# A change to a kernel

A Trainium2 kernel in raw Bass for eight cores. Each change is traced through the code before it is run; then its result is given, and at the end why.

## The inputs

From the reference program:

~~~python
kernel_name = 'mk_prb_d1_jaxref_1024_c22093'
def setup_inputs(seed: int = 0):
    np.random.seed(seed)
    _w = jnp.asarray
    def _L0_attn_setup():
        import jax, jax.numpy as jnp
        import numpy as np
        BSZ, T, DM, N = (8, 4096, 1024, 64)
        LN_EPS = 1e-05
        key = jax.random.key(seed)
        ks = jax.random.split(key, 7)
        return {'x': jax.random.normal(ks[0], (BSZ, T, DM), jnp.float32), 'log_A': jax.random.normal(ks[1], (DM, N), jnp.float32) * 0.01 - 4.0, 'B_param': jax.random.normal(ks[2], (DM, N), jnp.float32) * 0.01, 'C_param': jax.random.normal(ks[3], (DM, N), jnp.float32) * 0.01, 'D_param': jnp.ones((DM,), jnp.float32), 'log_dt': jax.random.normal(ks[4], (DM,), jnp.float32) * 0.01 - 4.0, 'ln_gamma': jnp.ones((DM,), jnp.float32), 'ln_beta': jnp.zeros((DM,), jnp.float32), 'W_out': jax.random.normal(ks[5], (DM, DM), jnp.float32) / np.sqrt(DM).astype(np.float32), 'b_out': jnp.zeros((DM,), jnp.float32)}
    _L0_attn_in = _L0_attn_setup()
    def _L0_ffn_setup():
        import jax, jax.numpy as jnp
        import numpy as np
        EMB = 1024
        FF = 4 * EMB
        def _ternary(w):
            scale = jnp.maximum(jnp.mean(jnp.abs(w)), 1e-08)
            w_t = jnp.clip(jnp.round(w / scale), -1.0, 1.0)
            return w + jax.lax.stop_gradient(w_t - w)
        key = jax.random.key(seed)
        kx, k1, k2, kb1, kb2 = jax.random.split(key, 5)
        x = jax.random.normal(kx, (4, 2048, EMB), dtype=jnp.float32)
        lim1 = 1.0 / np.sqrt(EMB)
        lim2 = 1.0 / np.sqrt(FF)
        W1 = jax.random.uniform(k1, (FF, EMB), jnp.float32, -lim1, lim1)
        b1 = jax.random.uniform(kb1, (FF,), jnp.float32, -lim1, lim1)
        W2 = jax.random.uniform(k2, (EMB, FF), jnp.float32, -lim2, lim2)
        b2 = jax.random.uniform(kb2, (EMB,), jnp.float32, -lim2, lim2)
        return {'x': x, 'W1': W1, 'b1': b1, 'W2': W2, 'b2': b2}
    _L0_ffn_in = _L0_ffn_setup()
    _d = {
        "L0_attn_x": _L0_attn_in["x"],
        "L0_attn_log_A": _L0_attn_in["log_A"],
        "L0_attn_B_param": _L0_attn_in["B_param"],
        "L0_attn_C_param": _L0_attn_in["C_param"],
        "L0_attn_D_param": _L0_attn_in["D_param"],
        "L0_attn_log_dt": _L0_attn_in["log_dt"],
        "L0_attn_ln_gamma": _L0_attn_in["ln_gamma"],
        "L0_attn_ln_beta": _L0_attn_in["ln_beta"],
        "L0_attn_W_out": _L0_attn_in["W_out"],
        "L0_attn_b_out": _L0_attn_in["b_out"],
        "L0_ffn_W1": _L0_ffn_in["W1"],
        "L0_ffn_b1": _L0_ffn_in["b1"],
        "L0_ffn_W2": _L0_ffn_in["W2"],
        "L0_ffn_b2": _L0_ffn_in["b2"],
    }
    _x0 = _d["L0_attn_x"]
    _d["L0_attn_x"] = jax.random.normal(jax.random.fold_in(jax.random.key(seed), 1), (8, 2048, 1024), dtype=_x0.dtype)
    del _x0
    return _d
~~~

## The kernel

This version passes the check below. Parts that the changes do not touch are left out, as marked.

~~~python
import math
import numpy as np
from contextlib import ExitStack
import concourse.bass as bass
import concourse.mybir as mybir
from concourse.bass_utils import run_bass_kernel_spmd
F32 = mybir.dt.float32
BF16 = mybir.dt.bfloat16
FP8 = mybir.dt.float8e4
U8 = mybir.dt.uint8
U32 = mybir.dt.uint32
AF = mybir.ActivationFunctionType
ALU = mybir.AluOpType
AX = mybir.AxisListType
T, D, NS, L, M, FF = 2048, 1024, 64, 128, 16, 4096
NU = 4
KX = 5
NKX = KX + 1
PAIRS = [(k, j) for k in range(NKX) for j in range(k + 1)]
NR = len(PAIRS)
NV = NR + NKX + 1
RW = 64
LAM0 = math.exp(-8.0)
TSn = 2048.0
EPS = 1e-5
NB, BT, NF, NP = 4, 512, 32, 16
ONE8, MINUS8 = 56.0, 184.0
NRES = 7
W1_ORDER = [7, 8, 9, 0, 10, 11, 1, 12, 13, 2, 14, 3, 4, 15, 5, 6]
W1_RANK = {p: i for i, p in enumerate(W1_ORDER)}
STREAM_SLOT = {7: 2, 8: 1, 9: 0, 10: 2, 11: 1, 12: 0, 13: 1, 14: 0, 15: 0}
# ... lines 32 to 37 stand in the diff
    ii = np.arange(L, dtype=np.float64)
    dif = ii[None, :] - ii[:, None]
    mask = dif >= 0
    cP = np.zeros((128, (NU + 1) * 128), dtype=np.float64)
    for k in range(NU):
        cP[:, k * 128:(k + 1) * 128] = np.where(
# ... lines 44 to 62 left out
    for hf in range(2):
# ... lines 64 to 69 left out
def build_nc():
    nc = bass.Bass("TRN2", target_bir_lowering=False)
    def din(name, shape):
        return nc.dram_tensor(name, shape, F32, kind="ExternalInput")
    x_in = din("x", [T, D])
# ... lines 75 to 81 stand in the diff
    b2 = din("b2", [D])
    cP_in = din("cP", [128, (NU + 1) * 128])
    cQ_in = din("cQ", [128, M * NR])
    cWE_in = din("cWE", [NV, M * 128])
    cC_in = din("cC", [128, 514])
    cID_in = din("cID", [128, 128])
    out_t = nc.dram_tensor("out", [T, D], F32, kind="ExternalOutput")
# ... lines 89 to 110 left out
    w2q8 = at("w2q8", NF * 1024, FP8, a_W2Q)
# ... lines 112 to 127 left out
    woT = at("woT", 8 * 1024, BF16, a_H1)
    gm = [at(f"gm{k}", D, BF16, a_H1 + 16384 + 2048 * k) for k in range(NU + 1)]
    VTs = [at(f"VTs{i}", 512, BF16, a_H1 + 26624 + 1024 * i) for i in range(2)]
    Va = [at(f"Va{i}", 8 * RW, BF16, a_H1 + 28672 + 1024 * i) for i in range(2)]
    S = at("S", 8 * NR, F32, a_H1 + 30720)
    mst = at("mst", 8 * NR, F32, a_H1 + 31392)
    cQs = [at(f"cQsb{i}", NR, BF16, a_H1 + 32064 + 64 * i) for i in range(2)]
    gx = [at(f"gx{i}", 1024, F32, a_H2 + 4096 * i) for i in range(4)]
    yws = [at(f"yws{i}", D, F32, a_H2 + 16384 + 4096 * i) for i in range(2)]
    PF = at("PF", (NU + 1) * 128, F32, a_H2 + 28672)
    wv = [at("wv0", M * 128, BF16, a_H2 + 24576), at("wv1", M * 128, BF16, a_R)]
    PP = [at(f"PP{i}", (NU + 1) * 128, BF16, a_R + 4096 + 1280 * i) for i in range(2)]
    cQ = at("cQs", M * NR, F32, a_R + 6656)
    lA = at("lA_s", 512, F32, a_W2Q)
    lB = at("lB_s", 512, F32, a_W2Q + 2048)
    lC = at("lC_s", 512, F32, a_W2Q + 4096)
    dte = at("dte", 512, F32, a_W2Q + 6144)
    lG = at("lG", 512, F32, a_W2Q + 8192)
    wgD = at("wgD", 512, F32, a_W2Q + 10240)
    wk = [at(f"wk{k}", 512, F32, a_W2Q + 12288 + 2048 * k) for k in range(NKX)]
    wg = [at(f"wg{k}", 512, F32, a_W2Q + 24576 + 2048 * k) for k in range(NU)]
# ... lines 149 to 151 left out
    xr = [at(f"xr{i}", D, F32, a_XT + 8192 * i) for i in range(2)]
# ... lines 153 to 155 left out
    osb = [at(f"osb{i}", D, F32, a_XT + 24576 + 4096 * i) for i in range(2)]
# ... lines 157 to 160 left out
    def small(name, cols, dt=F32):
        return at(name, cols, dt, place(cols * (2 if dt == BF16 else 4)))
    cst = small("cst", 4)
    bns = small("bns", M * 12)
    mv = small("mv", 2 * M)
# ... lines 166 to 172 left out
    sb = small("sb", M)
    par = small("pars", NF + 24)
    b1s = par[:, 0:NF]
    gam8, bet8, D8 = (par[:, NF + 8 * i:NF + 8 * i + 8] for i in range(3))
    ab1 = small("ab1", NP)
    ab2 = small("ab2", NP)
# ... lines 179 to 184 stand in the diff
    pX = nc.alloc_psum_tensor("pX", [128, 1024], F32)
    pQ = nc.alloc_psum_tensor("pQ", [128, 1024], F32)
    pY = nc.alloc_psum_tensor("pY", [128, 1024], F32)
    pW = nc.alloc_psum_tensor("pW", [128, 1024], F32)
    ptile = [pX, pQ, pY, pW]
    pA = [t_[:, hf * 512:(hf + 1) * 512] for t_ in ptile for hf in range(2)]
    xbank = [pX[:, 0:512].bitcast(BF16), pX[:, 512:1024].bitcast(BF16)]
    vbank = pQ[:, 512:1024].bitcast(BF16)
    st = ExitStack()
    def sem(name):
        return st.enter_context(nc.semaphore(name))
    def bc_row(t, off, n=128, width=D):
        return bass.AP(t, off, [[0, n], [1, width]])
    with st:
        d_rows = sem("d_rows")
        d_cC = sem("d_cC")
        d_abc = sem("d_abc")
        d_x = [sem(f"d_x{i}") for i in range(4)]
        d_xl = [sem(f"d_xl{i}") for i in range(4)]
# ... lines 204 to 210 stand in the diff
        d_g2 = [sem(f"d_g2_{i}") for i in range(4)]
        d_p2 = [sem(f"d_p2_{i}") for i in range(3)]
        d_yw = [sem(f"d_yw{i}") for i in range(2)]
        d_tot = sem("d_tot")
# ... lines 215 to 218 left out
        d_out = [sem(f"d_out{i}") for i in range(2)]
        s_cst = sem("s_cst")
        s_zero = sem("s_zero")
        s_row = sem("s_row")
        s_exp = sem("s_exp")
        s_gh = sem("s_gh")
        s_w = sem("s_w")
        s_wgD = sem("s_wgD")
        s_wg = sem("s_wg")
        s_bc = sem("s_bc")
        s_gm = sem("s_gm")
        s_mom = sem("s_mom")
        s_var = sem("s_var")
# ... lines 232 to 234 left out
        s_xn = sem("s_xn")
# ... lines 236 to 240 left out
        s_vm = sem("s_vm")
        s_vtr = sem("s_vtr")
        s_vt = sem("s_vt")
# ... lines 244 to 247 left out
        s_ab1 = sem("s_ab1")
# ... lines 249 to 256 left out
        s_mm2 = sem("s_mm2")
        s_ep = sem("s_ep")
        with nc.Block() as blk:
            @blk.sync
            def _(sy):
                sy.dma_start(rows[0:2, :], rows_in.ap()).then_inc(d_rows, 16)
                for dst, o in ((lA, 0), (lB, 512), (lC, 1024)):
# ... lines 264 to 274 stand in the diff
                    elif p < NRES:
                        if p == 3:
                            sy.wait_ge(s_mom, 1)
                        sy.dma_start(kr[p - 3][:, :], src).then_inc(d_kr[p - 3], 16)
                    else:
# ... lines 280 to 288 stand in the diff
                    elif n == 1:
                        sy.wait_ge(s_xn, 16)
                    elif n == 2:
                        sy.wait_ge(d_yw[0], 16 * 8)
                        sy.wait_ge(d_yw[1], 16 * 8)
                    elif n == 3:
                        sy.wait_ge(s_ssm, M)
                    else:
                        sy.wait_ge(s_q1, NRES + n - 4 + 1)
                    sy.dma_start(g2[n % 4][:, :],
                                 w1_in.ap()[NRES + n, :, :]).then_inc(d_g2[n % 4], 16)
                def load_w2_sum(i):
                    if i < 4:
                        sy.wait_ge(s_q1, 3 + i + 1)
                    else:
                        sy.wait_ge(s_ab2, i - 3)
                    sy.dma_start(kr[i % 4][:, :],
                                 w2_in.ap()[W2_ORDER[i], :, :]).then_inc(d_kr[i % 4], 16)
                def load_w2(n):
                    if n == 0:
                        sy.wait_ge(s_mm1, NF)
                    elif n == 1:
                        sy.wait_ge(s_ssm, M)
                    elif n == 2:
                        sy.wait_ge(s_mm1, 2 * NF)
# ... lines 314 to 328 stand in the diff
                sy.wait_ge(s_tot2, 1)
                sy.dma_start(scr_t.ap(), tot[:, 1:2]).then_inc(d_tot, 16)
                sy.wait_ge(d_tot, 16)
                sy.dma_start(tb[:, :], bc_row(scr_t, 0, 128, 128)).then_inc(d_tb, 16)
                for n in range(2, NP - 3):
                    load_w2(n)
                sy.wait_ge(s_mm1, 3 * NF)
                sy.dma_start(bo_bc[:, :], bc_row(bout, 0)).then_inc(d_bias, 16)
                sy.dma_start(b2_bc[:, :], bc_row(b2, 0)).then_inc(d_bias, 16)
                def load_xy(e):
                    sl = slice(e * 128, (e + 1) * 128)
                    if e >= 2:
                        sy.wait_ge(s_ep, e - 1)
                    else:
                        sy.wait_ge(s_q2, NP)
                    sy.dma_start(xr[e % 2][:, :], x_in.ap()[sl, :]).then_inc(d_xr[e % 2], 16)
# ... lines 345 to 358 stand in the diff
                gp.memset(wv[1][:, :], 0.0)
                gp.memset(Va[0][:, :], 0.0)
                gp.memset(Va[1][:, :], 0.0).then_inc(s_zero, 1)
                gp.dma_start(cID[:, :], cID_in.ap()).then_inc(d_cid, 16)
                gp.dma_start(par[:, :], par_in.ap()).then_inc(d_par, 16)
                gp.dma_start(cQ[:, :], cQ_in.ap()).then_inc(d_par, 16)
                gp.dma_start(PF[:, :], cP_in.ap()).then_inc(d_par, 16)
# ... lines 366 to 391 stand in the diff
                ac.wait_ge(s_row, 1)
                ac.activation(dte[:, :], pY[:, 0:512], AF.Exp)
                ac.wait_ge(d_abc, 48)
                ac.activation(lA[:, :], lA[:, :], AF.Exp).then_inc(s_exp, 1)
# ... lines 396 to 405 stand in the diff
                    ac.wait_ge(s_var, g + 1)
                    ac.activation(sd.ap().unsqueeze(2)[:, 2 * g:2 * g + 2, :],
                                  mv3[:, 2 * g:2 * g + 2, 1:2], AF.Sqrt,
                                  bias=cst[:, 2:3]).then_inc(s_sq1, 1)
                def sqrt2(g):
                    ac.wait_ge(s_rs, g + 1)
                    ac.activation(sd2[:, 2 * g:2 * g + 2], y2[:, 2 * g:2 * g + 2], AF.Sqrt,
                                  bias=cst[:, 2:3]).then_inc(s_sq2, 1)
                def normalise(c):
                    ac.wait_ge(s_rs, c // 2 + 1)
                    if c >= 4:
                        ac.wait_ge(s_Q, c - 3)
                    ac.activation(xn[c % 4][:, :], gx[c % 4][:, :], AF.Identity,
                                  bias=sb[:, c:c + 1],
# ... lines 420 to 425 stand in the diff
                    ac.wait_ge(s_vtr, c + 1)
                    if c >= 2:
                        ac.wait_ge(s_ssm, c - 1)
                    ac.activation(VTs[c % 2][:, :], vbank[:, 0:512], AF.Copy,
                                  bias=0.0, scale=1.0).then_inc(s_vt, 1)
                def abs1(n):
                    p = W1_ORDER[n]
                    if p >= NRES:
                        sl = STREAM_SLOT[p]
                        ac.wait_ge(d_rw[sl], 16 * (STREAM_USE[p] + 1))
                        src = dst = rw[sl]
                    else:
                        if p < 3:
                            ac.wait_ge(d_res1[p], 16)
                            src = res1[p]
                        else:
                            ac.wait_ge(d_kr[p - 3], 16)
                            src = kr[p - 3]
                        ac.wait_ge(s_ab1, n)
                        dst = junk
                    ac.activation(dst[:, :], src[:, :], AF.Abs,
                                  accum_out=ab1[:, n:n + 1]).then_inc(s_ab1, 1)
                def yT_evict(i):
                    ac.wait_ge(s_ssm, i + 1)
                    if i >= 2:
                        ac.wait_ge(s_wout, i - 1)
                    ac.activation(yT[i % 2][:, :], pY[:, :], AF.Copy,
                                  bias=0.0, scale=1.0).then_inc(s_yTev, 1)
                def yW_evict(i):
                    ac.wait_ge(s_wout, i + 1)
                    if i >= 2:
                        ac.wait_ge(d_yw[i % 2], 16 * (i // 2))
                    ac.activation(yws[i % 2][:, :], pW[:, :], AF.Copy,
# ... lines 459 to 479 stand in the diff
                        xT_evict(c + 2)
                    if c + 1 < M:
                        VT_evict(c + 1)
                    if c + 3 < M:
# ... lines 484 to 492 stand in the diff
                        yW_evict(c - 1)
                yW_evict(M - 1)
                def gelu(b, f):
                    n = b * NF + f
                    ac.wait_ge(s_mm1, n + 1)
                    ac.activation(h[b][:, f * BT:(f + 1) * BT], pA[n % 8], AF.Gelu,
                                  bias=b1s[:, f:f + 1]).then_inc(s_gelu, 1)
                def abs2(i):
                    ac.wait_ge(d_kr[i % 4], 16 * (i // 4 + 2))
                    if i < 13:
                        dst = kr[i % 4]
                    else:
                        ac.wait_ge(s_ab2, i)
                        dst = junk
                    ac.activation(dst[:, :], kr[i % 4][:, :], AF.Abs,
                                  accum_out=ab2[:, i:i + 1]).then_inc(s_ab2, 1)
                done = 0
# ... lines 510 to 516 stand in the diff
            def _(dv):
                dv.memset(cst[:, 0:1], 0.0)
                dv.memset(cst[:, 1:2], 1.0)
                dv.memset(cst[:, 2:3], EPS)
                dv.memset(cst[:, 3:4], 0.0)
                dv.memset(onesf[:, :], 1.0)
                dv.memset(tot[:, :], 0.0).then_inc(s_cst, 1)
                mv3 = mv.ap().rearrange("p (c two) -> p c two", two=2)
                def stats(c):
                    if c < 4:
                        dv.wait_ge(d_x[c], 16)
                    else:
# ... lines 529 to 541 stand in the diff
                    dv.reciprocal(rstd[:, cs], sd[:, cs])
                    dv.drain()
                    dv.tensor_tensor(vt1.ap().unsqueeze(2)[:, cs, :], mv3[:, cs, 1:2],
                                     rstd.ap().unsqueeze(2)[:, cs, :], ALU.mult)
                    dv.scalar_tensor_tensor(sb.ap().unsqueeze(2)[:, cs, :], mv3[:, cs, 0:1], -1.0,
                                            rstd.ap().unsqueeze(2)[:, cs, :],
                                            ALU.mult, ALU.mult)
                    dv.drain()
                    dv.tensor_tensor(y2[:, cs], vt1[:, cs], rstd[:, cs],
                                     ALU.mult).then_inc(s_rs, 1)
                    dv.tensor_scalar(sa[:, cs], rstd[:, cs], 1.0, None, ALU.add)
                def finish_pair2(g):
                    cs = slice(2 * g, 2 * g + 2)
                    dv.wait_ge(s_sq2, g + 1)
                    dv.reciprocal(rstd2[:, cs], sd2[:, cs])
                    dv.drain()
                def power(k):
                    dv.tensor_tensor(wk[k][:, :], wk[k - 1][:, :], lG[:, :],
                                     ALU.mult).then_inc(s_w, 1)
                def times_gamma(k):
                    dv.tensor_tensor(wg[k][:, :], wk[k][:, :], gh[:, :],
                                     ALU.mult).then_inc(s_wg, 1)
                dv.wait_ge(s_exp, 1)
# ... lines 565 to 624 stand in the diff
                                     ALU.mult).then_inc(s_u, 1)
                def make_V(c):
                    dv.wait_ge(s_Q, c)
                    if c == 1:
                        dv.tensor_copy(S3[:, :, :], q3).then_inc(s_S, 1)
                    else:
                        dv.tensor_tensor(S3[:, :, :], S3[:, :, :], q3, ALU.add).then_inc(s_S, 1)
                    dv.drain()
                    if c >= 2:
                        dv.wait_ge(s_vtr, c - 1)
# ... lines 635 to 640 stand in the diff
                        finish_pair(c // 2 + 2)
                    if c + 1 < M:
                        make_V(c + 1)
# ... lines 644 to 648 left out
                def set_threshold(src, o):
                    dv.tensor_scalar(thr[:, o:o + 1], src, 1.0 / (FF * D), 1e-8,
                                     ALU.mult, ALU.max)
                    dv.drain()
                    dv.tensor_scalar(thr[:, o + 1:o + 2], thr[:, o:o + 1], 0.5, None, ALU.mult)
                    dv.tensor_scalar(thr[:, o + 2:o + 3], thr[:, o:o + 1], -0.5, None, ALU.mult)
                    dv.drain()
                def quant(src, dst8, dstw, p, o, done):
                    cs = slice(p * 2048, (p + 1) * 2048)
# ... lines 658 to 662 left out
                    dv.drain()
                    dv.tensor_tensor(dstw[:, ws], dstw[:, ws], mbw[p % 2],
                                     ALU.bitwise_or).then_inc(done, 1)
                dv.wait_ge(s_ab1, NP)
                dv.tensor_reduce(tot[:, 0:1], ab1[:, :], AX.X, ALU.add).then_inc(s_tot1, 1)
# ... lines 668 to 679 left out
                dv.wait_ge(s_ab2, NP)
                dv.tensor_reduce(tot[:, 1:2], ab2[:, :], AX.X, ALU.add).then_inc(s_tot2, 1)
                dv.wait_ge(d_tb, 16)
                dv.tensor_reduce(tot[:, 2:3], tb[:, :], AX.X, ALU.add)
                dv.drain()
# ... lines 685 to 695 left out
                dv.drain()
                for e in range(M):
# ... lines 698 to 700 left out
                    dv.scalar_tensor_tensor(xr[i][:, :], xr[i][:, :], sa[:, e:e + 1],
                                            yr[i][:, :], ALU.mult, ALU.add)
                    dv.drain()
                    dv.scalar_tensor_tensor(xr[i][:, :], bo_bc[:, :], sb[:, e:e + 1],
                                            xr[i][:, :], ALU.add, ALU.add)
# ... lines 706 to 717 stand in the diff
                    for hf in range(2):
                        inst = te.matmul(ps[:, hf * 512:(hf + 1) * 512],
                                         cC[:, o + hf * 128:o + (hf + 1) * 128], src[:, :],
                                         start=True, stop=True)
                    inst.then_inc(s_bc, 1)
                def transpose_x(c):
                    te.wait_ge(s_xn, c + 1)
                    if c >= 2:
                        te.wait_ge(s_xTev, c - 1)
                    for b in range(8):
                        inst = te.transpose(xbank[c % 2][:, b * 128:(b + 1) * 128],
                                            xn[c % 4][:, b * 128:(b + 1) * 128], cID[:, :])
                    inst.then_inc(s_T, 1)
                def chunk_Q(c):
                    te.wait_ge(s_u, c + 1)
                    if c >= 1:
                        te.wait_ge(s_S, c)
                    for b in range(8):
                        inst = te.matmul(pQ[:, b * NR:(b + 1) * NR],
                                         xn[c % 4][:, b * 128:(b + 1) * 128], cQs[c % 2][:, :],
                                         start=True, stop=True)
                    inst.then_inc(s_Q, 1)
                def transpose_V(c):
                    te.wait_ge(s_vm, c + 1)
                    if c >= 1:
                        te.wait_ge(s_vt, c)
                    for i in range(4):
# ... lines 745 to 820 stand in the diff
                te.wait_ge(s_tot1, 1)
                te.matmul(pQ[:, 0:1], onesf[:, :], tot[:, 0:1],
                          start=True, stop=True).then_inc(s_sc, 1)
                wout(M - 1)
                def mm1(b, f):
# ... lines 826 to 830 left out
                    if n == 3:
                        te.wait_ge(s_vt, M)
# ... lines 833 to 839 left out
                    for k in range(8):
                        inst = te.matmul(pA[n % 8],
                                         w1q8[:, f * 1024 + k * 128:f * 1024 + (k + 1) * 128],
                                         x3[:, k, :, :], start=(k == 0), stop=(k == 7))
                    inst.then_inc(s_mm1, 1)
# ... lines 845 to 862 stand in the diff
                    for f in range(NF):
                        mm1(b, f)
                for b in range(NB):
                    mm2(b)
    return nc
def kernel(**inputs):
# ... lines 869 to 878 left out
    shared = {
# ... lines 880 to 882 left out
        "rows": np.ascontiguousarray(np.concatenate(
            [f["L0_attn_log_dt"].reshape(2, 512), f["L0_attn_ln_gamma"].reshape(2, 512),
             f["L0_attn_D_param"].reshape(2, 512), sel], axis=1)),
# ... lines 886 to 892 stand in the diff
            .reshape(NP, 128, 2048)),
        "w2": np.ascontiguousarray(
            f["L0_ffn_W2"].T.reshape(NP, 2, 128, D).transpose(0, 2, 1, 3).reshape(NP, 128, 2048)),
# ... lines 896 to 906 left out
~~~

## The check

Each version is built for the chip and then run in the instruction-level simulator with its race detector on. The run must end, and the outputs must be finite and agree with the reference within bounds. A version can fail by a data race, a semaphore race, a deadlock, NaN or inf, wrong values, a read of memory that it has not written, or a refusal by the build. The simulator fills memory that was never written with NaN and refuses most reads of bytes that still belong to an earlier tile.

## Change 1, to the kernel above

~~~diff
--- before.py
+++ after.py
@@ -32,6 +32,9 @@
 STREAM_PREV = {10: 7, 11: 8, 12: 9, 13: 11, 14: 12, 15: 14}
 STREAM_USE = {p: sum(1 for q in STREAM_SLOT if q < p and STREAM_SLOT[q] == STREAM_SLOT[p])
               for p in STREAM_SLOT}
+BC_ORDER = [NU] + list(range(NU))
+CUTS = [slice(0, 512), slice(512, 1024)]
+LAST_CUTS = [slice(0, 512), slice(512, 768), slice(768, 1024)]
 W2_ORDER = list(range(3, NP)) + [0, 1, 2]
 def _host_constants():
     c = {}
@@ -75,7 +78,7 @@
     abc_in = din("abc", [128, 3 * 512])
     rows_in = din("rows", [2, 3 * 512 + 128])
     par_in = din("par", [128, NF + 24])
-    wo_in = din("wo", [8, 128, D])
+    wo_in = din("wo", [4, 128, 2048])
     bout = din("bout", [D])
     w1_in = din("w1", [NP, 128, 2048])
     w2_in = din("w2", [NP, 128, 2048])
@@ -179,6 +182,7 @@
     tot = small("tot", 4)
     thr = small("thr", 8)
     onesf = small("onesf", 128)
+    dump = small("dump", 1)
     tb = small("tb", 128)
     nc.const_aps.register(F32, 0.0, cst[:, 0:1])
     nc.const_aps.register(F32, 1.0, cst[:, 1:2])
@@ -204,7 +208,7 @@
         d_par = sem("d_par")
         d_cid = sem("d_cid")
         d_we = sem("d_we")
-        d_wo = sem("d_wo")
+        d_wo = [sem(f"d_wo{i}") for i in range(2)]
         d_res1 = [sem(f"d_res1_{i}") for i in range(3)]
         d_kr = [sem(f"d_kr{i}") for i in range(4)]
         d_rw = [sem(f"d_rw{i}") for i in range(3)]
@@ -264,11 +268,13 @@
                     sy.dma_start(dst[:, :], abc_in.ap()[:, o:o + 512]).then_inc(d_abc, 16)
                 sy.dma_start(cC[:, :], cC_in.ap()).then_inc(d_cC, 16)
                 for c in range(4):
-                    if c == 3:
-                        sy.wait_ge(d_x[1], 16)
                     sy.dma_start(gx[c][:, :],
                                  x_in.ap()[c * 128:(c + 1) * 128, :]).then_inc(d_x[c], 16)
-                for p in W1_ORDER:
+                def load_x(c):
+                    sy.wait_ge(s_xn, c - 3)
+                    sy.dma_start(gx[c % 4][:, :],
+                                 x_in.ap()[c * 128:(c + 1) * 128, :]).then_inc(d_xl[c % 4], 16)
+                def load_w1_sum(p):
                     src = w1_in.ap()[p, :, :]
                     if p < 3:
                         sy.dma_start(res1[p][:, :], src).then_inc(d_res1[p], 16)
@@ -280,9 +286,14 @@
                         sl = STREAM_SLOT[p]
                         if p in STREAM_PREV:
                             sy.wait_ge(s_ab1, W1_RANK[STREAM_PREV[p]] + 1)
-                        elif sl == 2:
-                            sy.wait_ge(d_x[2], 16)
                         sy.dma_start(rw[sl][:, :], src).then_inc(d_rw[sl], 16)
+                load_x(4)
+                load_x(5)
+                sy.wait_ge(d_wo[0], 32)
+                for n in range(NP):
+                    load_w1_sum(W1_ORDER[n])
+                    if n + 6 < M:
+                        load_x(n + 6)
                 def load_w1_again(n):
                     if n == 0:
                         sy.wait_ge(s_xn, 14)
@@ -314,15 +325,12 @@
                     else:
                         sy.wait_ge(s_q2, n + 1)
                     sy.dma_start(p2[n % 3][:, :], w2_in.ap()[3 + n, :, :]).then_inc(d_p2[n % 3], 16)
-                for n in range(4):
+                for n in range(6):
                     load_w1_again(n)
-                for i in range(4):
-                    load_w2_sum(i)
-                load_w1_again(4)
-                for n in range(5, NP - NRES):
+                for n in range(6, NP - NRES):
+                    load_w2_sum(n - 6)
                     load_w1_again(n)
-                    load_w2_sum(n - 1)
-                for i in range(NP - NRES - 1, NP):
+                for i in range(NP - NRES - 6, NP):
                     load_w2_sum(i)
                 load_w2(0)
                 load_w2(1)
@@ -345,14 +353,18 @@
                     sy.dma_start(yr[e % 2][:, :], scr_yw.ap()[sl, :]).then_inc(d_yr[e % 2], 16)
                 load_xy(0)
                 load_xy(1)
-                for e in range(M):
+                for e in range(M - 1):
                     sy.wait_ge(s_ep, e + 1)
                     sy.dma_start(out_t.ap()[e * 128:(e + 1) * 128, :],
                                  osb[e % 2][:, :]).then_inc(d_out[e % 2], 16)
                     if e + 2 < M:
                         load_xy(e + 2)
+                for i, cs in enumerate(LAST_CUTS):
+                    sy.wait_ge(s_ep, M + i)
+                    sy.dma_start(out_t.ap()[(M - 1) * 128:M * 128, cs],
+                                 osb[1][:, cs]).then_inc(d_out[1], 16)
                 sy.wait_ge(d_out[0], 16 * 8)
-                sy.wait_ge(d_out[1], 16 * 8)
+                sy.wait_ge(d_out[1], 16 * (7 + len(LAST_CUTS)))
             @blk.gpsimd
             def _(gp):
                 gp.memset(wv[0][:, :], 0.0)
@@ -366,26 +378,16 @@
                 gp.wait_ge(s_zero, 1)
                 gp.dma_start(wv[0][0:NV, :], cWE_in.ap()).then_inc(d_we, 16)
                 gp.dma_start(wv[1][RW:RW + NV, :], cWE_in.ap()).then_inc(d_we, 16)
-                gp.wait_ge(s_exp, 1)
-                for b in range(8):
-                    gp.dma_start(woT[:, b * 1024:(b + 1) * 1024],
-                                 wo_in.ap()[b, :, :]).then_inc(d_wo, 16)
-                def load_x(c):
-                    gp.wait_ge(s_xn, c - 3)
-                    gp.dma_start(gx[c % 4][:, :],
-                                 x_in.ap()[c * 128:(c + 1) * 128, :]).then_inc(d_xl[c % 4], 16)
+                gp.wait_ge(d_x[1], 16)
+                for q in range(4):
+                    gp.dma_start(woT[:, q * 2048:(q + 1) * 2048],
+                                 wo_in.ap()[q, :, :]).then_inc(d_wo[q // 2], 16)
                 def store_yw(i):
                     gp.wait_ge(s_yWev, i + 1)
                     gp.dma_start(scr_yw.ap()[i * 128:(i + 1) * 128, :],
                                  yws[i % 2][:, :]).then_inc(d_yw[i % 2], 16)
-                for c in range(4, 7):
-                    load_x(c)
-                for c in range(M):
-                    if c + 7 < M:
-                        load_x(c + 7)
-                    if c >= 1:
-                        store_yw(c - 1)
-                store_yw(M - 1)
+                for i in range(M):
+                    store_yw(i)
             @blk.scalar
             def _(ac):
                 ac.wait_ge(s_cst, 1)
@@ -396,10 +398,12 @@
                 ac.wait_ge(s_row, 2)
                 ac.activation(gh[:, :], pQ[:, 0:512], AF.Copy, bias=0.0,
                               scale=1.0).then_inc(s_gh, 1)
+                ac.activation(dump[:, :], cst[:, 0:1], AF.Sqrt, bias=cst[:, 2:3])
                 mv3 = mv.ap().rearrange("p (c two) -> p c two", two=2)
-                def gm_evict(k):
-                    ac.wait_ge(s_bc, k + 1)
-                    ps = pW if k % 2 == 0 else pY
+                def gm_evict(i):
+                    k = BC_ORDER[i]
+                    ac.wait_ge(s_bc, i + 1)
+                    ps = pW if i % 2 == 0 else pY
                     ac.activation(gm[k][:, :], ps[:, :], AF.Copy, bias=0.0,
                                   scale=1.0).then_inc(s_gm, 1)
                 def sqrt1(g):
@@ -420,6 +424,10 @@
                                   scale=rstd[:, c:c + 1]).then_inc(s_xn, 1)
                 def xT_evict(c):
                     ac.wait_ge(s_T, c + 1)
+                    if c == 8:
+                        ac.wait_ge(s_ab1, W1_RANK[10] + 1)
+                    if c == 12:
+                        ac.wait_ge(s_ab1, W1_RANK[13] + 1)
                     ac.activation(xT[:, c * 1024:(c + 1) * 1024], xbank[c % 2],
                                   AF.Copy, bias=0.0, scale=1.0).then_inc(s_xTev, 1)
                 def VT_evict(c):
@@ -459,21 +467,19 @@
                                   bias=0.0, scale=1.0).then_inc(s_yWev, 1)
                 gm_evict(0)
                 gm_evict(1)
+                gm_evict(2)
                 sqrt1(0)
-                gm_evict(2)
+                gm_evict(3)
                 normalise(0)
+                gm_evict(4)
+                sqrt2(0)
                 normalise(1)
-                gm_evict(3)
-                sqrt2(0)
-                gm_evict(4)
                 xT_evict(0)
-                xT_evict(1)
                 sqrt1(1)
                 VT_evict(0)
                 normalise(2)
+                xT_evict(1)
                 sqrt2(1)
-                abs1(0)
-                done = 1
                 for c in range(M):
                     yT_evict(c)
                     if c + 2 < M:
@@ -484,9 +490,10 @@
                         normalise(c + 3)
                     if c % 2 == 1 and c // 2 + 2 < 8:
                         sqrt2(c // 2 + 2)
-                    if done < NP:
-                        abs1(done)
-                        done += 1
+                    if 1 <= c < M - 1:
+                        abs1(c - 1)
+                    if c >= M - 2:
+                        abs1(c)
                     if c % 2 == 0 and c // 2 + 2 < 8:
                         sqrt1(c // 2 + 2)
                     if c >= 1:
@@ -510,7 +517,7 @@
                 for b in range(NB):
                     for f in range(NF):
                         gelu(b, f)
-                        if done < NP and b * NF + f == 5 + 3 * done:
+                        if done < NP and b * NF + f == 22 + 3 * done:
                             abs2(done)
                             done += 1
             @blk.vector
@@ -529,13 +536,15 @@
                         dv.wait_ge(d_xl[c % 4], 16 * (c // 4))
                     dv.bn_stats(bns[:, c * 12:c * 12 + 6], gx[c % 4][:, 0:512])
                     dv.bn_stats(bns[:, c * 12 + 6:c * 12 + 12], gx[c % 4][:, 512:1024])
+                def aggregate(g):
+                    dv.bn_aggr(mv[:, 4 * g:4 * g + 2], bns[:, 24 * g:24 * g + 12])
+                    dv.bn_aggr(mv[:, 4 * g + 2:4 * g + 4],
+                               bns[:, 24 * g + 12:24 * g + 24]).then_inc(s_var, 1)
                 def stats_pair(g):
                     stats(2 * g)
                     stats(2 * g + 1)
                     dv.drain()
-                    dv.bn_aggr(mv[:, 4 * g:4 * g + 2], bns[:, 24 * g:24 * g + 12])
-                    dv.bn_aggr(mv[:, 4 * g + 2:4 * g + 4],
-                               bns[:, 24 * g + 12:24 * g + 24]).then_inc(s_var, 1)
+                    aggregate(g)
                 def finish_pair(g):
                     cs = slice(2 * g, 2 * g + 2)
                     dv.wait_ge(s_sq1, g + 1)
@@ -565,60 +574,46 @@
                 dv.wait_ge(d_abc, 48)
                 dv.tensor_tensor(lA[:, :], lA[:, :], dte[:, :], ALU.mult)
                 dv.tensor_tensor(lB[:, :], lB[:, :], dte[:, :], ALU.mult)
-                dv.drain()
-                dv.tensor_scalar(lG[:, :], lA[:, :], LAM0, -TSn, ALU.subtract, ALU.mult)
-                dv.tensor_tensor(wk[0][:, :], lC[:, :], lB[:, :], ALU.mult).then_inc(s_w, 1)
-                dv.drain()
                 dv.wait_ge(s_gh, 1)
                 dv.wait_ge(s_row, 3)
-                times_gamma(0)
-                power(1)
                 dv.tensor_tensor(wgD[:, :], gh[:, :], pQ[:, 512:1024],
                                  ALU.mult).then_inc(s_wgD, 1)
                 dv.drain()
+                dv.tensor_tensor(wk[0][:, :], lC[:, :], lB[:, :], ALU.mult).then_inc(s_w, 1)
+                dv.tensor_scalar(lG[:, :], lA[:, :], LAM0, -TSn, ALU.subtract, ALU.mult)
+                dv.drain()
+                times_gamma(0)
+                power(1)
+                dv.drain()
                 times_gamma(1)
                 power(2)
-                stats_pair(0)
+                stats(0)
+                dv.drain()
                 times_gamma(2)
                 power(3)
+                stats(1)
                 dv.drain()
+                aggregate(0)
                 times_gamma(3)
                 power(4)
                 dv.drain()
                 power(5)
                 finish_pair(0)
-                stats_pair(1)
-                finish_pair2(0)
                 v3 = [Va[i].ap().rearrange("p (b r) -> p b r", r=RW) for i in range(2)]
                 m3 = mst.ap().rearrange("p (b r) -> p b r", r=NR)
                 S3 = S.ap().rearrange("p (b r) -> p b r", r=NR)
                 q3 = pQ[:, 0:8 * NR].rearrange("p (b r) -> p b r", r=NR)
-                dv.wait_ge(s_mom, 1)
-                dv.wait_ge(d_par, 48)
-                dv.wait_ge(s_zero, 1)
-                for k in range(NKX):
-                    r0 = k * (k + 1) // 2
-                    dv.tensor_tensor(
-                        m3[:, :, r0:r0 + k + 1],
-                        pQ[:, k * 8:k * 8 + 8].unsqueeze(2).to_broadcast([128, 8, k + 1]),
-                        gam8.unsqueeze(2).to_broadcast([128, 8, k + 1]), ALU.mult)
-                for i in range(2):
-                    dv.tensor_tensor(
-                        v3[i][:, :, NR:NR + NKX],
-                        pQ[:, 0:8 * NKX].rearrange("p (k b) -> p b k", b=8),
-                        bet8.unsqueeze(2).to_broadcast([128, 8, NKX]), ALU.mult)
-                    inst = dv.tensor_tensor(v3[i][:, :, NR + NKX:NR + NKX + 1],
-                                            D8.unsqueeze(2), bet8.unsqueeze(2), ALU.mult)
-                inst.then_inc(s_vm, 1)
-                finish_pair(1)
                 def make_u(c):
                     dv.wait_ge(s_xn, c + 1)
-                    if c == 0:
-                        dv.wait_ge(s_gm, NU + 1)
                     if c >= 2:
                         dv.wait_ge(s_ssm, c - 1)
                     for k in range(NU + 1):
+                        if c == 0:
+                            dv.wait_ge(s_gm, BC_ORDER.index(k) + 1)
                         dv.tensor_tensor(u[c % 2][k][:, :], xn[c % 4][:, :], gm[k][:, :], ALU.mult)
+                    if c == 0:
+                        finish_pair2(0)
+                        dv.wait_ge(d_par, 48)
                     dv.tensor_scalar(cQs[c % 2][:, :], cQ[:, c * NR:(c + 1) * NR],
                                      rstd2[:, c:c + 1], None, ALU.mult)
                     dv.tensor_scalar(PP[c % 2][:, :], PF[:, :], rstd2[:, c:c + 1], None,
@@ -635,6 +630,28 @@
                     dv.tensor_tensor(v3[c % 2][:, :, 0:NR], S3[:, :, :], m3[:, :, :],
                                      ALU.mult).then_inc(s_vm, 1)
                 make_u(0)
+                stats(2)
+                dv.wait_ge(s_mom, 1)
+                dv.wait_ge(d_par, 48)
+                dv.wait_ge(s_zero, 1)
+                for i in range(2):
+                    dv.tensor_tensor(
+                        v3[i][:, :, NR:NR + NKX],
+                        pQ[:, 0:8 * NKX].rearrange("p (k b) -> p b k", b=8),
+                        bet8.unsqueeze(2).to_broadcast([128, 8, NKX]), ALU.mult)
+                    dv.tensor_tensor(v3[i][:, :, NR + NKX:NR + NKX + 1],
+                                     D8.unsqueeze(2), bet8.unsqueeze(2), ALU.mult)
+                for k in range(NKX):
+                    r0 = k * (k + 1) // 2
+                    inst = dv.tensor_tensor(
+                        m3[:, :, r0:r0 + k + 1],
+                        pQ[:, k * 8:k * 8 + 8].unsqueeze(2).to_broadcast([128, 8, k + 1]),
+                        gam8.unsqueeze(2).to_broadcast([128, 8, k + 1]), ALU.mult)
+                inst.then_inc(s_vm, 1)
+                stats(3)
+                dv.drain()
+                aggregate(1)
+                finish_pair(1)
                 finish_pair2(1)
                 for c in range(M):
                     if c % 2 == 1 and c // 2 + 2 < 8:
@@ -706,12 +723,12 @@
                     dv.drain()
                     if e >= 2:
                         dv.wait_ge(d_out[i], 16 * (e // 2))
-                    dv.wait_ge(s_mm2, 2 * e + 1)
-                    dv.tensor_tensor(osb[i][:, 0:512], ptile[e % 4][:, 0:512], xr[i][:, 0:512],
-                                     ALU.add)
-                    dv.wait_ge(s_mm2, 2 * e + 2)
-                    dv.tensor_tensor(osb[i][:, 512:1024], ptile[e % 4][:, 512:1024],
-                                     xr[i][:, 512:1024], ALU.add).then_inc(s_ep, 1)
+                    for n, cs in enumerate(LAST_CUTS if e == M - 1 else CUTS):
+                        dv.wait_ge(s_mm2, 2 * e + n + 1)
+                        inst = dv.tensor_tensor(osb[i][:, cs], ptile[e % 4][:, cs], xr[i][:, cs],
+                                                ALU.add)
+                        if e == M - 1 or n == 1:
+                            inst.then_inc(s_ep, 1)
             @blk.tensor
             def _(te):
                 def bc_pair(ps, src, o):
@@ -745,76 +762,83 @@
                         inst = te.transpose(vbank[:, i * 128:(i + 1) * 128],
                                             Va[c % 2][:, i * 128:(i + 1) * 128], cID[:, :])
                     inst.then_inc(s_vtr, 1)
-                def ssm(c):
+                def ssm_local(c):
                     te.wait_ge(s_u, c + 1)
-                    te.wait_ge(s_vt, c + 1)
                     if c >= 1:
                         te.wait_ge(s_yTev, c)
                     for hb in range(2):
-                        blocks = range(4 * hb, 4 * hb + 4)
                         for k in range(NU + 1):
-                            for b in blocks:
+                            for b in range(4 * hb, 4 * hb + 4):
                                 bs = slice(b * 128, (b + 1) * 128)
                                 te.matmul(pY[:, bs], u[c % 2][k][:, bs],
                                           PP[c % 2][:, k * 128:(k + 1) * 128],
                                           start=(k == 0 and b == 4 * hb), stop=False)
-                        for b in blocks:
-                            inst = te.matmul(pY[:, b * 128:(b + 1) * 128],
-                                             VTs[c % 2][:, (b // 2) * 128:(b // 2 + 1) * 128],
-                                             wv[b % 2][:, c * 128:(c + 1) * 128],
-                                             start=False, stop=(b == 4 * hb + 3))
+                def ssm_state(c):
+                    te.wait_ge(s_vt, c + 1)
+                    for b in range(8):
+                        inst = te.matmul(pY[:, b * 128:(b + 1) * 128],
+                                         VTs[c % 2][:, (b // 2) * 128:(b // 2 + 1) * 128],
+                                         wv[b % 2][:, c * 128:(c + 1) * 128],
+                                         start=False, stop=(b % 4 == 3))
                     inst.then_inc(s_ssm, 1)
                 def wout(i):
                     te.wait_ge(s_yTev, i + 1)
                     if i >= 1:
                         te.wait_ge(s_yWev, i)
                     for hf in range(2):
+                        if i == 0:
+                            te.wait_ge(d_wo[hf], 32)
                         for b in range(8):
+                            q = hf * 4096 + b * 512
                             inst = te.matmul(pW[:, hf * 512:(hf + 1) * 512],
                                              yT[i % 2][:, b * 128:(b + 1) * 128],
-                                             woT[:, b * 1024 + hf * 512:b * 1024 + (hf + 1) * 512],
+                                             woT[:, q:q + 512],
                                              start=(b == 0), stop=(b == 7))
                     inst.then_inc(s_wout, 1)
+                def keep_warm(n):
+                    for _ in range(n):
+                        te.matmul(pX[:, 0:128], onesf[:, :], onesf[:, :], start=True, stop=True)
+                te.wait_ge(s_cst, 1)
+                keep_warm(5)
                 te.wait_ge(d_rows, 16)
                 for i, dst in enumerate((pY[:, 0:512], pQ[:, 0:512], pQ[:, 512:1024])):
                     te.matmul(dst, rows[0:2, 1536:1664], rows[0:2, i * 512:(i + 1) * 512],
                               start=True, stop=True).then_inc(s_row, 1)
+                keep_warm(6)
                 te.wait_ge(d_cC, 16)
+                te.wait_ge(s_wgD, 1)
+                bc_pair(pW, wgD, 256)
+                te.wait_ge(s_exp, 1)
                 for k in range(NU):
                     te.wait_ge(s_wg, k + 1)
-                    if k == 1:
-                        te.wait_ge(s_exp, 1)
-                    if k >= 2:
-                        te.wait_ge(s_gm, k - 1)
-                    bc_pair(pW if k % 2 == 0 else pY, wg[k], 0)
-                te.wait_ge(s_wgD, 1)
-                te.wait_ge(s_gm, NU - 1)
-                bc_pair(pW, wgD, 256)
+                    if k >= 1:
+                        te.wait_ge(s_gm, k)
+                    bc_pair(pY if k % 2 == 0 else pW, wg[k], 0)
+                te.wait_ge(d_cid, 16)
+                transpose_x(0)
                 for k in range(NKX):
                     te.wait_ge(s_w, k + 1)
                     for j in range(4):
-                        o = k * 8 + j
                         inst = te.matmul(
                             pQ[:, k * 8:k * 8 + 8].rearrange("p (h j) -> p j h", j=4)[:, j, :],
                             wk[k][:, j * 128:(j + 1) * 128], cC[:, 512:514],
                             start=True, stop=True)
                 inst.then_inc(s_mom, 1)
-                te.wait_ge(d_cid, 16)
-                transpose_x(0)
-                transpose_x(1)
-                transpose_V(0)
+                te.wait_ge(s_gm, NU + 1)
                 te.wait_ge(d_we, 32)
-                te.wait_ge(s_gm, NU + 1)
                 for c in range(M):
-                    if c + 1 < M:
+                    if c >= 1 and c + 1 < M:
                         chunk_Q(c)
-                    ssm(c)
+                    ssm_local(c)
+                    if c == 0:
+                        transpose_V(0)
+                        transpose_x(1)
+                        chunk_Q(0)
+                    ssm_state(c)
                     if c + 2 < M:
                         transpose_x(c + 2)
                     if c + 1 < M:
                         transpose_V(c + 1)
-                    if c == 1:
-                        te.wait_ge(d_wo, 16 * 8)
                     if c >= 1:
                         wout(c - 1)
                 te.wait_ge(s_S, M - 1)
@@ -845,18 +869,19 @@
                 def mm2(b):
                     for tk in range(4):
                         e = b * 4 + tk
+                        cuts = LAST_CUTS if e == M - 1 else CUTS
                         if e < 4:
                             te.wait_ge(s_gelu, 3 * NF + 24 + 2 * e + 2)
                         else:
                             te.wait_ge(s_ep, e - 3)
-                        for hf in range(2):
+                        for cs in cuts:
                             for f in range(NF):
-                                if e == 0 and hf == 0 and f % 2 == 0:
+                                if e == 0 and cs.start == 0 and f % 2 == 0:
                                     te.wait_ge(s_q2, f // 2 + 1)
                                 inst = te.matmul(
-                                    ptile[e % 4][:, hf * 512:(hf + 1) * 512],
+                                    ptile[e % 4][:, cs],
                                     h[b][:, f * BT + tk * 128:f * BT + (tk + 1) * 128],
-                                    w2q8[:, f * 1024 + hf * 512:f * 1024 + (hf + 1) * 512],
+                                    w2q8[:, f * 1024 + cs.start:f * 1024 + cs.stop],
                                     start=(f == 0), stop=(f == NF - 1))
                             inst.then_inc(s_mm2, 1)
                 for b in range(NB):
@@ -886,7 +911,9 @@
         "par": np.ascontiguousarray(np.concatenate(
             [f["L0_ffn_b1"].reshape(NF, 128).T, cols(f["L0_attn_ln_gamma"]),
              cols(f["L0_attn_ln_beta"]), cols(f["L0_attn_D_param"])], axis=1)),
-        "wo": np.ascontiguousarray(f["L0_attn_W_out"].T.reshape(8, 128, D)),
+        "wo": np.ascontiguousarray(
+            f["L0_attn_W_out"].T.reshape(2, 4, 128, 2, 512).transpose(3, 0, 2, 1, 4)
+            .reshape(4, 128, 2048)),
         "bout": f["L0_attn_b_out"],
         "w1": np.ascontiguousarray(
             f["L0_ffn_W1"].reshape(NP, 2, 128, 8, 128).transpose(0, 4, 1, 3, 2)
~~~

### Trace

1. The hunks, in order.
- Constants: BC_ORDER = [4,0,1,2,3], CUTS, LAST_CUTS (512, 256, 256 columns).
- `wo_in` becomes [4,128,2048]; `dump` is new; `d_wo` becomes two semaphores.
- Sync: waits on `d_x[1]` and `d_x[2]` go; `load_x` moves from gpsimd; `load_w1_sum` follows `d_wo[0]>=32`; W1 and W2 reloads are reordered; the last output goes out in three DMAs.
- Gpsimd: four woT DMAs after `d_x[1]`; `store_yw` loop alone.
- Scalar: dummy Sqrt, `gm_evict` by BC_ORDER, `s_ab1` waits in `xT_evict(8)` and `(12)`, `abs1` and `abs2` later.
- Vector: prologue reordered; the `s_mom` block follows `make_u(0)`; epilogue by cuts.
- Tensor: `ssm` split in two, woT index, `keep_warm` into pX, `bc_pair` order, `mm2` by cuts.
- Host: `wo` layout.

2. Does the woT layout match? W_out.T row = q*512 + bb*128 + p, column = hf*512 + j. The transpose (3,0,2,1,4) gives [hf, q, p, bb, j], so DMA number hf*2+q lands at woT offset hf*4096 + (4q+bb)*512. That equals `q = hf * 4096 + b * 512`. DMAs 0,1 raise `d_wo[0]` to 32 and hold hf=0; DMAs 2,3 hold hf=1. The waits in `wout(0)` ask for the full 32. woT lies at a_H1..+16384, below gm.

3. The `bc_pair` order. Issue 0 is wgD into pW; issues 1 to 4 are wg0→pY, wg1→pW, wg2→pY, wg3→pW. `gm_evict(i)` reads pW for even i and pY for odd i, into gm[4], gm[0], gm[1], gm[2], gm[3]. These agree. Issue k+1 reuses the tile of eviction k-1, which `s_gm >= k` covers. wg0 overwrites pY after `s_exp`, which follows the `dte` read on ScalarE. `make_u(0)` waits 2,3,4,5,1 for k=0..4, enough for each. `ssm_local(0)` follows `s_gm >= 5`.

4. pQ in the prologue. The moment matmuls write pQ[:,0:48] after `s_w >= k+1`. wk[0] is now written after wgD and a `dv.drain()`, and wgD follows `s_gh`, so ScalarE's read of bank 0 is done. VectorE reads pQ bank 0 after `s_mom`; its last m3 op carries `s_vm`=1. `transpose_V(0)` waits `s_vm >= 1`, and `chunk_Q(0)` comes after it on TensorE, so the overwrite of pQ[:,0:168] is behind that read. `vbank` is bank 1, last read by wgD, which `s_wgD` covers.

5. `keep_warm` writes pX bank 0 after `s_cst`, reading `onesf`, memset ahead of the `s_cst` instruction. `transpose_x(0)` follows on the same engine, and matmuls complete in program order. `dump` is written only; its inputs `cst[:,0:1]` and `cst[:,2:3]` are set before `s_cst`.

6. Split ssm. pY banks 0 and 1 each get `start=True` once (k=0, b=0 and b=4). Between `ssm_local(0)` and `ssm_state(0)` run `transpose_V`, `transpose_x(1)` and `chunk_Q(0)`, in pQ and pX only, so the written-bits of pY stay set.

7. Prologue deadlock? ScalarE `sqrt1(0)` needs `aggregate(0)`, which needs only x loads. `gm_evict(3)` and `(4)` need `times_gamma(2)` and `(3)`, both before `finish_pair(0)`. `make_u(0)` needs `normalise(0)`, then `sqrt2(0)`, both ahead of `normalise(1)`. `VT_evict(0)` needs `s_vm`=1, produced before `aggregate(1)`. `xT_evict(1)` needs `transpose_x(1)`, issued before `ssm_state(0)`. `normalise(2)` needs `finish_pair(1)`, which needs `sqrt1(1)`, issued earlier. No cycle forms.

8. Sync against ScalarE in the loop. `load_x(n+6)` waits `s_xn >= n+3`, that is `normalise(n+2)`, issued at trip n-1. `abs1(n)` runs at trip n+1 for n up to 13; trips 14 and 15 add 14 and 15, sixteen in all. Ranks: p10→3, p11→5, p12→7, p13→8, p15→13. At n=4, p10 waits `abs1(0)` (trip 1); n=5, p11 waits `abs1(1)`; n=7, p12 waits `abs1(2)`; n=8 (p12 is index 7, p13 index 9 by the list) needs a recount. W1_ORDER = 7,8,9,0,10,11,1,12,13,2,14,3,4,15,5,6 gives p10→4, p11→5, p12→7, p13→8, p14→10, p15→13. p13 waits `abs1(5)` (trip 6), then `load_x(14)`; `load_x(15)` at n=9 follows. x14 and x15 are needed by `normalise` at trips 11 and 12, and by `stats` a few trips earlier, after trip 6 or at it; that line is left out. p14 waits `abs1(7)`, p15 waits `abs1(10)` at trip 11 and is read at trip 14. No stall is visible.

9. `xT_evict(8)` at trip 6 waits `s_ab1 >= 5`; `abs1(4)` was issued at trip 5 on the same engine. `xT_evict(12)` at trip 10 waits 9; `abs1(8)` was at trip 9. Both are met. p10 is the last user of slot 2 and p13 of slot 1. The addresses of `rw` and `xT` are left out, as is what the removed `d_x[2]` wait guarded.

10. `abs2` timing. `abs2(i)` sits at gelu 22+3i, last at 67. `load_w2_sum(0..2)` interleave with reloads 6,7,8 and wait on `s_q1` only; i>=4 waits `s_ab2 >= i-3`. mm1 of b=0 needs the reloads, none of which sits behind an `s_ab2` wait. All 16 sums are issued: 0,1,2, then range(3,16).

11. The last tile, e=15, uses ptile[3] = pW. `s_mm2` reaches 30 after e=14, then 31, 32, 33 for the three cuts; `s_ep` reaches 16, 17, 18, matching `M + i`; `d_out[1]` totals 7+3 = 10 DMAs, 160. The counts agree.

12. Are the cuts in separate banks? A bank holds 512 fp32. pW[:,0:512] is one bank; pW[:,512:768] and pW[:,768:1024] share the second. VectorE, n=1: `dv.wait_ge(s_mm2, 32)`, then `tensor_tensor(osb[1][:,512:768], pW[:,512:768], ...)`. TensorE raises `s_mm2` to 32 and goes straight into 32 matmuls into pW[:,768:1024]; the only wait in `mm2` for e=15 is `s_ep >= 12`, ahead of the cuts loop. Nothing holds TensorE until the read ends, and nothing holds the read until `s_mm2` is 33. All 128 partitions are involved on both sides. The Trainium skill, PSUM — Partial Sum Buffer, states that a TensorE write and a VectorE read in one bank and quadrant collide even at disjoint columns, and that guards go by bank, not by address. The old code kept each read in a bank whose group had ended. The values alone would hold: `start=True` of the third cut clears bits, not data, and the second group is already complete.

13. Weighing. Steps 2 to 11 close on printed lines, apart from overlaps of `rw`, `xT` and g2 whose addresses are not printed; a fault there would likely also be an unordered access. Step 12 is certain on every schedule: a VectorE read and TensorE writes to the second bank of pW have no order between them. The forecast is a PSUM bank conflict on the last output tile, reported as a data race.

Verdict before the run: it fails with a data race (chance of passing: 10 in 100).

### Result

The version failed with a data race.

~~~text
PsumBankConflict: PSUM bank conflict (core 0): DVE READ(pW) and the earlier PE WRITE(pW) both use PSUM bank 7, partitions 0-31, and nothing orders them: the earlier instruction is PE instruction #3454 and engine DVE is only synchronized with PE instructions through #3433.
Prior Instruction I-5646 :  PE Matmult out=[dt.float32@pW_set+768:[[1024, 128], [1, 256]]] in=[dt.float8e4@w2q8_44_set+21248:[[32768, 128], [1, 256]], dt.bfloat16@h3_48_set+10624:[[16384, 128], [1, 128]]] start_tensor_calc=False stop_tensor_calc=False tile_size=(128, 128) tile_position=(0, 0) 
Current Instruction I-1807 : DVE TensorTensor out=[dt.float32@osb1_135_set+512:[[1024, 128], [1, 256]]] in=[dt.float32@pW_set+512:[[1024, 128], [1, 256]], dt.float32@xr1_129_set+512:[[1024, 128], [1, 256]]] op=AluOpType.add  update:S[s_ep]++1
~~~

## Trying a fix

Step 12 found this: DVE's pW+512 read is ordered after PE #3433, the second cut's end, while #3454 writes pW+768 at f=20, both in bank 7. The third cut needs another bank: pX's second, free once `s_ep` is 13, keeps all three cuts.

~~~diff
--- before.py
+++ after.py
@@ -726,5 +726,6 @@
                     for n, cs in enumerate(LAST_CUTS if e == M - 1 else CUTS):
                         dv.wait_ge(s_mm2, 2 * e + n + 1)
-                        inst = dv.tensor_tensor(osb[i][:, cs], ptile[e % 4][:, cs], xr[i][:, cs],
+                        ps = pX if cs.start == 768 else ptile[e % 4]
+                        inst = dv.tensor_tensor(osb[i][:, cs], ps[:, cs], xr[i][:, cs],
                                                 ALU.add)
                         if e == M - 1 or n == 1:
@@ -876,9 +877,12 @@
                             te.wait_ge(s_ep, e - 3)
                         for cs in cuts:
+                            ps = pX if cs.start == 768 else ptile[e % 4]
+                            if cs.start == 768:
+                                te.wait_ge(s_ep, M - 3)
                             for f in range(NF):
                                 if e == 0 and cs.start == 0 and f % 2 == 0:
                                     te.wait_ge(s_q2, f // 2 + 1)
                                 inst = te.matmul(
-                                    ptile[e % 4][:, cs],
+                                    ps[:, cs],
                                     h[b][:, f * BT + tk * 128:f * BT + (tk + 1) * 128],
                                     w2q8[:, f * 1024 + cs.start:f * 1024 + cs.stop],
~~~

The third cut's group now fills pX[:,768:1024], and nothing writes that bank afterwards. Its previous reader is tile 12, whose last add raises `s_ep` to 13, so the added wait orders the overwrite; tile 12 needs only `s_mm2` 26, raised long before, so no cycle forms. Counts stay 33, 18 and 160. What remains is a fault hidden in the last adds or DMAs or in the final comparison, which is a small risk. Chance of passing: 91 in 100.

The patched version passed the check.

The pass confirms that the two-bank placement closes the reported conflict and that the check shows no second fault; the patched version was not run on a chip. It cures the fault and keeps all three cuts. The price is one wait that the bank's reuse needs: TensorE's third group now stands behind VectorE's last add of tile 12. Tile 12 needs more than `s_mm2` 26: it also waits for earlier output DMAs through `d_out[0]`, but these store earlier tiles and do not depend on the third group, so no cycle forms. The printed code shows no other place that needs this repair.

## Why change 1 failed

The rule comes from the Trainium skill, PSUM — Partial Sum Buffer: a TensorE write and a VectorE read in one bank and quadrant collide even at disjoint columns. On a chip this gives a collision error and likely wrong values read. In the original kernel each half filled a whole bank and was read only after its group had ended.

The trace in hindsight. Step 12 decided it, with the pair and bank that the message reports. Its remark "The values alone would hold" covers only the written-bits; a colliding read on the chip mostly returns wrong data.

Step 7 says that `aggregate(0)` "needs only x loads", but on VectorE it also stands behind the waits on `s_exp`, `d_abc`, `s_gh` and `s_row`. ScalarE issues its part of these before `sqrt1(0)`, so the conclusion of no cycle stands.

Step 8 began with one wrong rank ("p10→3"; it is 4) and one wrong index ("p13 index 9 by the list"; it is 8), and its recount corrected both. It also puts x14 and x15 at `stats` "after trip 6 or at it", which rested on left-out lines, so step 13 claims too much when it lets steps 2 to 11 close on printed lines apart from the overlaps.

Step 9 left the addresses of `rw` and `xT` open. The patched version keeps the waits it examined, and the simulator found no race there.

To carry over. When a matmul output is cut into pieces narrower than 512 fp32 columns so that evacuation can start early, work out the bank of each piece. A semaphore must order each VectorE or ScalarE read of a piece against every TensorE write to the same bank and quadrant, whichever columns the write touches.
